# Two attention layers, each followed by a top-2 mixture-of-experts feed-forward

A Trainium2 kernel in raw Bass, and a series of changes to it. Each change is traced through the code, then its result is given.

Each engine runs its own hand-written instruction stream, and semaphores such as `qk_ps`, `qk_hi`, `qk_lo` and `qk_out` carry every order between the streams. Between the two layers a loop over `NC` = 8 chunks of 512 tokens has PE project K and Q into PSUM, ACT copy the fp16 high part into `qk16`, and DVE write the low part beside it. SP stores both parts to `qk_dram`, six stores per chunk, and `qk16` has two slots chosen by `c % 2`, so ACT waits on `qk_out` before it reuses a slot. Later SP loads chunks back into `k3`, `q3`, `kmask` and `qmask`, and PE, ACT and DVE run the attention tiles as a software pipeline over `g`, with Pool's part in a loop over `step`. Expert feed-forward loops stand before and after this part, with rows scattered by indirect DMA.

## The inputs

The reference program's inputs, by name, type and shape:

~~~text
x: float32 [64, 64, 128]
ctx_1024: float32 [64, 64, 128]
mask_Bx1x1xS2_bf1: bool [64, 1, 1, 64]
g_xattn: float32 [2]
g_ffn: float32 [2]
L0_xattn_Wq: float32 [128, 128]
L0_xattn_bq: float32 [128]
L0_xattn_Wqa: float32 [128, 16]
L0_xattn_bqa: float32 [16]
L0_xattn_Wk: float32 [128, 128]
L0_xattn_bk: float32 [128]
L0_xattn_Wka: float32 [128, 16]
L0_xattn_bka: float32 [16]
L0_xattn_Wv: float32 [128, 128]
L0_xattn_bv: float32 [128]
L0_xattn_Wt: float32 [128, 128]
L0_xattn_bt: float32 [128]
L0_xattn_Wp: float32 [128, 128]
L0_xattn_bp: float32 [128]
L0_ffn_W_router: float32 [128, 8]
L0_ffn_b_router: float32 [8]
L0_ffn_W1: float32 [8, 128, 512]
L0_ffn_b1: float32 [8, 512]
L0_ffn_W2: float32 [8, 512, 128]
L0_ffn_b2: float32 [8, 128]
L1_xattn_Wq: float32 [128, 128]
L1_xattn_Wk: float32 [128, 128]
L1_xattn_Wv: float32 [128, 128]
L1_xattn_Wo: float32 [128, 128]
L1_ffn_router_w: float32 [8, 128]
L1_ffn_w1: float32 [8, 128, 512]
L1_ffn_w2: float32 [8, 512, 128]
~~~

## The kernel

This version passes the check below. Parts that the changes do not touch are left out, as marked.

~~~python
from contextlib import ExitStack
import concourse.bass as bass
from concourse import mybir
ALU = mybir.AluOpType
ACT = mybir.ActivationFunctionType
F32 = mybir.dt.float32
F16 = mybir.dt.float16
U32 = mybir.dt.uint32
I32 = mybir.dt.int32
U8 = mybir.dt.uint8
AX = mybir.AxisListType.X
ds = bass.ds
P = 128
D = 128
SEQ = 64
NB = 64
NTOK = NB * SEQ
NT = NTOK // P
CT_TILES = 4
CHUNK = CT_TILES * P
NC = NTOK // CHUNK
NP = NC // 2
CB = CHUNK // SEQ
H, DH = 16, 8
HP = H // 2
HG = 4
E, FF, TOPK = 8, 512, 2
FC = FF // P
SLOTS = NTOK * TOPK
TILE = 256
CAP = NTOK + TILE
ROW16 = 2 * D + 2
TILES = (SLOTS // TILE + E, SLOTS // TILE)
FIX0 = E * CAP
XS_ROWS = E * CAP + E * TILE
DUMMY = SLOTS
Y_ROWS = SLOTS + 2 * E * TILE
WSCALE = 256.0
EPS = 1e-5
BIG = 3.0e38
QK_PARTS = ((0, 1, 0), (0, 0, 1))
QK_ROWS = 3 * HG * DH
QK_SCALE = (float(DH) ** -0.5, 1.0)
MASKED = -60000.0
STORED = 32
XS_LEAD = 8
def bc(ap, axis, n):
    shape = list(ap.shape)
    shape.insert(axis, n)
    return ap.unsqueeze(axis).broadcast_to(shape)
def build(nc, A, out):
    ctx = ExitStack()
    with ctx:
        def sb(name, shape, dt=F32):
            return ctx.enter_context(nc.sbuf_tensor(name, shape, dt))
        def sem(name):
            return ctx.enter_context(nc.semaphore(name))
        xs = [nc.dram_tensor(f"xs{l}", [XS_ROWS, ROW16], F16).ap() for l in range(2)]
        ys = [nc.dram_tensor(f"ys{l}", [Y_ROWS, D], F32).ap() for l in range(2)]
        qk_dram = [nc.dram_tensor(n, [NC, QK_ROWS, HG, CHUNK], F16).ap() for n in ("q_parts", "k_parts")]
        nmax_dram = nc.dram_tensor("max_rows", [2, HG, HG, HG * CHUNK], F16).ap()
        mask_dram = nc.dram_tensor("mask_row", [NT, P], F16).ap()
        X = sb("X", [P, NT, D])
        XN = sb("XN", [P, NT, D])
        W = sb("W", [P, 11, D])
        wq, wqT, wk, wkT, wv, wtT, wp, wq1T, wk1T, wv1T, wo1T = (W[:, i, :] for i in range(11))
        wa = sb("wa", [P, 2, H])
        wr = sb("wr", [P, 2, E])
# ... lines 69 to 136 left out
        WORK = int(109.5 * 1024)
# ... lines 138 to 205 left out
        PS = ctx.enter_context(nc.psum_tensor("PS", [P, 8, 512], F32))
        PF = PS[:, :, :].rearrange("p b n -> p (b n)")
        def banks(b, n):
            return PF[:, b * 512:b * 512 + n]
        w_in = sem("w_in")
        x_in = [sem(f"x_in{c}") for c in range(NC)]
# ... lines 212 to 243 left out
        xn3, x3t_ps, x3t_sb = sem("xn3"), sem("x3t_ps"), sem("x3t_sb")
        qk_ps, qk_hi, qk_lo = sem("qk_ps"), sem("qk_hi"), sem("qk_lo")
        qk_out = [sem(f"qk_out{u}") for u in range(2)]
        mask_rows, mask_T, mask_sb, mask_out = (sem(f"mask_{k}") for k in ("rows", "T", "sb", "out"))
        blank = sem("blank")
# ... lines 249 to 264 left out
        def expert_tiles(engine, l, step):
            for q in range(XS_LEAD):
                step(0, q)
            with engine.Fori(1, TILES[l] // XS_LEAD) as i:
                for q in range(XS_LEAD):
                    step(i, q)
        def tiles(c):
            return slice(c * CT_TILES, (c + 1) * CT_TILES)
        def cols(c):
            return slice(c * CHUNK, (c + 1) * CHUNK)
        def pair(p):
            return slice(2 * p * CT_TILES, (2 * p + 2) * CT_TILES)
        def slots(l, c):
            return tiles(c if l == 0 else c % 4)
        NW = 12
        QK_STORES = 6 * 16
        QK_LOADS = 3 + HG
        LEAD = 6
        G0, G1 = -LEAD - 2, NT + 12
        BANK_XT, BANK_LG, BANK_RANK = (2, 7), (3, 7), (6, 7)
        BANK_Q, BANK_K = (2, 5), (3, 6)
        LG0, RANK0, TOTAL0 = 256, 320, 384
        def chunk_at(g, lead):
            k, rest = divmod(g - lead, CT_TILES)
            return k if rest == 0 and 0 <= k < NC else None
        def pair_at(g, lead):
            k, rest = divmod(g - lead, 2 * CT_TILES)
            return k if rest == 0 and 0 <= k < NP else None
        @block.gpsimd
        def _(pool):
# ... lines 295 to 341 left out
            def scatter(l, c, parts=range(CT_TILES)):
                pool.wait_ge(rt[l]["packed"], c + 1)
                pool.wait_ge(rt[l]["ranked"], c // 2 + 1)
                for s in parts:
                    for k in range(TOPK):
                        T = c * CT_TILES + s
                        g.indirect_dma_start(xs[l], bass.IndirectOffsetOnAxis(adr_i[:, k, T:T + 1], 0),
                                             pack[:, c % 2, s, k, :], None).then_inc(scat[l][c % 2], 16)
            def experts(l):
                def step(i, q):
                    pool.wait_ge(ff["yrow"][q % 2], (i + before[l]) * (XS_LEAD // 2) + q // 2 + 1)
                    g.tensor_tensor(turn[:, q:q + 1], lane[0:1, :], lane[0:1, :], ALU.mult).then_inc(ff["turn"][0], 1)
                    for u in range(2):
                        g.indirect_dma_start(
                            ys[l], bass.IndirectOffsetOnAxis(xin[:, q, u, :].bitcast(U32)[:, D:D + 1], 0),
                            yrow[:, q, u, :], None).then_inc(ff["stored"][q], 16)
                expert_tiles(pool, l, step)
            for c in range(NC):
                scatter(0, c)
            experts(0)
            g.memset(kmask[:, 0, :, :, :], 0.0).then_inc(k_blank, 1)
            pool.wait_ge(x_ff[0], 1)
            g.memset(qmask[:, 0, :, :, :], 0.0).then_inc(q_blank, 1)
            g.memset(kmask[:, 1, :, :, :], 0.0).then_inc(k_blank, 1)
            g.memset(qmask[:, 1, :, :, :], 0.0).then_inc(q_blank, 1)
            pool.wait_ge(filled, 16 * (E + 1))
            for step in range(NT + 19):
                if step < NT:
                    pool.wait_ge(p_hi, step + 1)
                    if step >= 2:
                        pool.wait_ge(av_ps, step - 1)
                    g.tensor_tensor(p16[:, step % 2, 1, :], pexp[:, step % 2, :], p16[:, step % 2, 0, :],
                                    ALU.subtract).then_inc(p_lo, 1)
# ... lines 375 to 388 left out
        def y_rows(l, c):
            return ys[l][c * CHUNK * TOPK:(c + 1) * CHUNK * TOPK, :].rearrange("(s p k) d -> p s (k d)", p=P, k=TOPK)
        x_rows = A["x"].rearrange("(t p) d -> p t d", p=P)
        c_rows = A["ctx"].rearrange("(t p) d -> p t d", p=P)
        out_rows = out.rearrange("(t p) d -> p t d", p=P)
        @block.sync
        def _(sp):
# ... lines 396 to 434 left out
            def experts(l):
                def step(i, q):
                    wait(sp, ff["stored"][q], (i + before[l]) * STORED)
                    load_rows(sp, l, i * XS_LEAD + q, q)
                expert_tiles(sp, l, step)
                for q in range(XS_LEAD):
                    sp.wait_ge(ff["stored"][q], STORED * (before[l] + rounds[l]))
# ... lines 442 to 448 left out
                sp.dma_start(out_rows[:, t, :], X[:, t, :]).then_inc(stored, 16)
            experts(0)
            y_load(0, 0)
            y_load(0, 1)
            sp.wait_ge(mask_rows, 1)
            sp.dma_start(mask_dram, mask16[:]).then_inc(mask_out, 16)
            def blocks(dst, which, c, s_):
                for j in range(HG):
                    sp.dma_start(dst[j:QK_ROWS:HG, c % 2, j, :, :], qk_dram[which][c, j:QK_ROWS:HG]).then_inc(s_, 16)
            def load(c):
                u = c % 2
                sp.wait_ge(k_blank, u + 1)
                if c >= 2:
                    sp.wait_ge(s_ps, CT_TILES * (c - 1))
                if c >= 3:
                    sp.wait_ge(st_ps, CT_TILES * (c - 2))
                sp.dma_start(k3[0:QK_ROWS, c % 3, :, :], qk_dram[1][c]).then_inc(qk_in[u], 16)
                sp.dma_start(q3[0:QK_ROWS, u, :, :], qk_dram[0][c]).then_inc(qk_in[u], 16)
                blocks(kmask, 1, c, qk_in[u])
                row = mask_dram[tiles(c), :].rearrange("s p -> (s p)").unsqueeze(0).unsqueeze(1)
                sp.dma_start(kmask[96:97, u, :, :, :].rearrange("o j r n -> o (j r) n"),
                             row.broadcast_to([1, H, CHUNK])).then_inc(qk_in[u], 16)
            def load_blocks(c):
                sp.wait_ge(q_blank, c % 2 + 1)
                if c >= 2:
                    sp.wait_ge(st_ps, CT_TILES * (c - 1))
                blocks(qmask, 0, c, qm_in[c % 2])
            def load_max(c):
                sp.wait_ge(nT_sb, c + 1)
                if c >= 1:
                    sp.wait_ge(n_in, 16 * c)
                for term in range(2):
                    diag = nmax_dram[term].rearrange("j b n -> (j b) n")[0:HG * HG:HG + 1, :]
                    sp.dma_start(diag, nmaxT[64 * term:64 * term + 64, :]).then_inc(n_out, 16)
                if c >= 2:
                    sp.wait_ge(st_ps, CT_TILES * (c - 1))
                sp.wait_ge(n_out, 32 * (c + 1))
                sp.dma_start(qmask[96:104, c % 2, :, :, :].rearrange("p j r n -> p j (r n)"),
                             nmax_dram.rearrange("t j b n -> (t j) b n")).then_inc(n_in, 16)
# ... lines 488 to 491 left out
            for c in range(NC):
                if c == 0:
                    for ahead in (2, 3, 4, 5):
                        y_load(0, ahead)
                elif c % 2 == 0 and c + 5 < NC:
                    y_load(0, c + 4)
                    y_load(0, c + 5)
                for n, which in enumerate((1, 0)):
                    sp.wait_ge(qk_lo, 2 * c + n + 1)
                    for third, part in enumerate(QK_PARTS[which]):
                        rows = qk_dram[which][c, third * 32:(third + 1) * 32]
                        sp.dma_start(rows.rearrange("i r n -> r i n"), qk16[:, c % 2, which, part, :])\
                            .then_inc(qk_out[c % 2], 16)
                if c in (4, 5):
                    sp.wait_ge(qk_out[c % 2], QK_STORES * 3)
                    if c == 4:
                        sp.wait_ge(blank, 1)
                        sp.wait_ge(mask_out, 16)
                    load(c - 4)
            for u in range(2):
                sp.wait_ge(qk_out[u], QK_STORES * NC // 2)
            for c in range(NC):
                load_blocks(c)
                load_max(c)
                if c + 2 < NC:
                    load(c + 2)
                w1_load(c)
            sp.wait_ge(st_ps, NT)
            sp.wait_ge(w1_lo[1], E)
            sp.dma_start(w2[:].rearrange("p (e c d) -> p e c d", e=E, c=FC),
                         A["w2_1"].rearrange("e (c p) d -> p e c d", p=P)).then_inc(w2_in[1], 16)
            sp.wait_ge(table, 2)
            sp.wait_ge(fix_read, 16 * (E - 1))
# ... lines 525 to 536 left out
        def _(pe):
            t = nc.tensor
            def mm(o, lhsT, rhs, start=True, stop=True):
                return t.matmul(o, lhsT, rhs, start=start, stop=stop, skip_group_check=True)
            pe.wait_ge(w_in, 16 * NW)
            pe.wait_ge(consts, 1)
            pe.wait_ge(fold_in, 2)
            mm(PS[:, 4, 0:H], wqT, wa[:, 0, :])
            mm(PS[:, 4, D:2 * D], wtT, wp)
            mm(PS[:, 4, 2 * D:3 * D], wqT, wp)
            mm(PS[0:1, 5, 0:D], btq[:, 0:1], wp)
            mm(PS[:, 5, D:D + 1], wa32[:, 0, :, :].rearrange("p j h -> p (j h)"), bcol[:, 0:1]).then_inc(fold_ps, 1)
            def q_logits(c):
                pe.wait_ge(xt_done, c + 1)
                pe.wait_ge(fold_sb, 1)
                j = 32 * (c % 4)
                mm(PS[j:j + 32, 6 + c // 4, :], wqqa, xnT[:, cols(c)]).then_inc(soft["logits"], 1)
            for c in range(NC):
                pe.wait_ge(xn_done, c + 1)
# ... lines 556 to 569 left out
            def pooled(r, src, w):
# ... lines 571 to 575 left out
                for T in range(NT):
                    ins = mm(PF[:, 1024 + T * 32:1024 + (T + 1) * 32], src[:, T, :],
                             w2blk[:, T, :, :].rearrange("p b h -> p (b h)"))
                ins.then_inc(soft["pooled"], 1)
                pe.wait_ge(soft["pooled_sb"], r + 1)
                for i in range(2):
                    ins = mm(PS[:, 4 + i, :], w, xp[:, i * 512:(i + 1) * 512])
                ins.then_inc(soft["projected"], 1)
            pe.wait_ge(c_done, NC)
# ... lines 585 to 599 left out
            def values(c):
                pe.wait_ge(*((u_done, c - 1) if c >= 2 else (soft["head_prod"], 2)))
                mm(PS[:, 4 + c % 2, :], wv, ctT[:, cols(c)]).then_inc(v_ps, 1)
            def attended(c):
                pe.wait_ge(u_done, c + 1)
                if c >= 2:
                    pe.wait_ge(x1_done, c - 1)
                for s in range(CT_TILES):
                    o = PS[:, c % 2, s * D:(s + 1) * D]
                    T = c * CT_TILES + s
# ... lines 610 to 613 left out
            def route_transposed(l, c):
# ... lines 615 to 619 left out
                ins.then_inc(rt[l]["xT"], 1)
            def route_logits(l, c):
                pe.wait_ge(rt[l]["xT_sb"], c + 1)
                if c >= 1:
                    pe.wait_ge(rt[l]["lg"], c)
                for s in range(CT_TILES):
                    ins = mm(PS[:, BANK_LG[l], LG0 + s * E:LG0 + (s + 1) * E], rxt[:, s * P:(s + 1) * P], wr[:, l, :])
                ins.then_inc(rt[l]["logits"], 1)
            def route_rank(l, p):
                pe.wait_ge(rt[l]["mask"], p + 1)
                if p >= 1:
# ... lines 631 to 633 left out
                for s in range(2 * CT_TILES):
                    o = PS[:, BANK_RANK[l], RANK0 + s * E:RANK0 + (s + 1) * E]
                    mm(o, ones16[:], cum16[:], stop=False)
                    for b in range(s):
                        mm(o, ones16[:], sel16[:, t0 + b, :], start=False, stop=False)
                    ins = mm(o, tri16[:], sel16[:, t0 + s, :], start=False)
                ins.then_inc(rt[l]["rank"], 1)
            def route_total(l):
                pe.wait_ge(rt[l]["count"], NP)
                mm(PS[:, BANK_RANK[l], TOTAL0:TOTAL0 + E], ones16[:], cum16[:]).then_inc(total, 1)
            for p in range(NP + 1):
                for c in (2 * p, 2 * p + 1):
# ... lines 646 to 650 left out
                if p >= 1:
                    route_rank(0, p - 1)
                for c in (2 * p, 2 * p + 1):
                    if p < NP:
                        route_transposed(0, c)
                        route_logits(0, c)
            route_total(0)
            def experts(l):
                f, i0 = ff, before[l]
                pe.wait_ge(w1_lo[l], E)
                if l == 1:
                    pe.wait_ge(w2_in[1], 16)
                pe.wait_ge(table, l + 1)
                def gather(i, q):
                    v, m = q % 2, (i + i0) * (XS_LEAD // 2) + q // 2
                    pe.wait_ge(f["xin"][q], (i + i0) * 32 + 32)
                    wait(pe, f["xT_sb"][v], m)
                    o = PS[:, v, 0:TILE].bitcast(F16).rearrange("p (h u n) -> p h u n", h=2, u=2)
                    for u in range(2):
                        for h in range(2):
                            ins = t.transpose(o[:, h, u, :], xin[:, q, u, h * D:(h + 1) * D], ident16[:])
                    ins.then_inc(f["xT"][v], 1)
                def up(i, q, e):
                    v, m = q % 2, (i + i0) * (XS_LEAD // 2) + q // 2
                    pe.wait_ge(f["xT_sb"][v], m + 1)
                    wait(pe, f["hid"][v], m)
                    for c in range(FC):
                        o = PF[:, (2 + 2 * v) * 512 + c * TILE:(2 + 2 * v) * 512 + (c + 1) * TILE]
                        for k, (w, h) in enumerate(((w1h, 0), (w1h, 1), (w1l, 0))):
                            ins = mm(o, w[:, ds(e * FF + c * P, P)], xgT[:, v, h, :], start=k == 0, stop=k == 2)
                    ins.then_inc(f["up"][v], 1)
                def down(i, q, e):
                    v, m = q % 2, (i + i0) * (XS_LEAD // 2) + q // 2
                    pe.wait_ge(f["hid"][v], m + 1)
                    wait(pe, f["yrow"][v], m)
                    for u in range(2):
                        for c in range(FC):
                            ins = mm(PS[:, 6 + v, u * D:(u + 1) * D], hid[:, v, c, u * P:(u + 1) * P],
                                     w2[:, ds(e * FF + c * D, D)], start=c == 0, stop=c == FC - 1)
                    ins.then_inc(f["y"][v], 1)
                def expert(tile):
                    return pe.value_load(eidx_i[0:1, l, ds(tile, 1)], min_val=0, max_val=E - 1)
                def round_(i, first, last):
                    for q in range(XS_LEAD):
                        if q < XS_LEAD - 1:
                            gather(i, q + 1)
                        elif not last:
                            gather(i + 1, 0)
                        up(i, q, expert(i * XS_LEAD + q))
                        if q >= 1:
                            down(i, q - 1, expert(i * XS_LEAD + q - 1))
                        elif not first:
                            down(i - 1, XS_LEAD - 1, expert(i * XS_LEAD - 1))
                n = TILES[l] // XS_LEAD
                gather(0, 0)
                round_(0, True, False)
                with pe.Fori(1, n - 1) as i:
                    round_(i, False, False)
                round_(n - 1, False, True)
                down(n - 1, XS_LEAD - 1, expert(TILES[l] - 1))
            experts(0)
            pe.wait_ge(mask_rows, 1)
            t.transpose(PS[:, 4, 0:NT], mask_f[:], ident[0:NT, 0:NT]).then_inc(mask_T, 1)
            for c in range(NC):
                pe.wait_ge(xn3, c + 1)
                if c >= 2:
                    pe.wait_ge(x3t_sb, c - 1)
                for s in range(CT_TILES):
                    ins = t.transpose(PS[:, c % 2, s * P:(s + 1) * P], XN[:, c * CT_TILES + s, :], ident[:])
                ins.then_inc(x3t_ps, 1)
                if c >= 2:
                    pe.wait_ge(qk_lo, 2 * (c - 1))
                mm(PS[:, BANK_K[c % 2], :], wk1T, ctT[:, cols(c)]).then_inc(qk_ps, 1)
                pe.wait_ge(x3t_sb, c + 1)
                mm(PS[:, BANK_Q[c % 2], :], wq1T, xnT1[:, c % 2, :]).then_inc(qk_ps, 1)
            def scores(T):
                c, s = T // CT_TILES, T % CT_TILES
                if s == 0:
                    pe.wait_ge(qk_in[c % 2], 16 * QK_LOADS * (c // 2 + 1))
                if T >= 1:
                    pe.wait_ge(s_max, T)
                for b in range(2):
                    q_ = slice(s * P + b * SEQ, s * P + (b + 1) * SEQ)
                    for r in range(HG):
                        ins = mm(PF[b * SEQ:(b + 1) * SEQ, r * 256:(r + 1) * 256], q3[0:97, c % 2, r, q_],
                                 kmask[0:97, c % 2, :, r, q_])
                ins.then_inc(s_ps, 1)
            def scores_by_key(T):
# ... lines 739 to 744 left out
                for b in range(2):
                    q_ = slice(s * P + b * SEQ, s * P + (b + 1) * SEQ)
                    for r in range(HG):
                        ins = mm(PF[b * SEQ:(b + 1) * SEQ, 1024 + r * 256:1024 + (r + 1) * 256],
                                 k3[0:104, c % 3, r, q_], qmask[0:104, c % 2, :, r, q_])
                ins.then_inc(st_ps, 1)
            def weigh(T):
# ... lines 752 to 757 left out
                for hp in range(HP):
                    for k, (h, v) in enumerate(((0, v9h), (0, v9l), (1, v9h))):
                        ins = mm(PS[:, 4, hp * 36:(hp + 1) * 36], p16[:, T % 2, h, hp * P:(hp + 1) * P],
                                 v[:, c % 2, s, 2 * hp:2 * hp + 2, :, :].rearrange("p h b n -> p (h b n)"),
                                 start=k == 0, stop=k == 2)
# ... lines 763 to 770 left out
            def project_heads(T):
                pe.wait_ge(oT_sb, T + 1)
                if T >= 1:
                    pe.wait_ge(x3_done, T)
                mm(PS[:, 6, 0:D], oT[:, T % 2, :], wo1T).then_inc(o_ps, 1)
            pe.wait_ge(mask_sb, 1)
            for g in range(G0, G1):
                if 0 <= g < NT:
                    scores_by_key(g)
                if 0 <= g + LEAD < NT:
                    scores(g + LEAD)
                if 0 <= g - 2 < NT:
                    weigh(g - 2)
                if 0 <= g - 3 < NT:
                    heads_transposed(g - 3)
                if 0 <= g - 4 < NT:
                    project_heads(g - 4)
                k = pair_at(g, 17)
                if k is not None:
                    route_logits(1, 2 * k + 1)
                k = chunk_at(g, 3 - LEAD)
                if k is not None:
                    pe.wait_ge(n_ready, k + 1)
                    before_lg, before_rank = (g - 17) // 8 + 1, (g - 18) // 8 + 1
                    if before_lg >= 1:
                        pe.wait_ge(rt[1]["lg"], 2 * before_lg)
                    if before_rank >= 1:
                        pe.wait_ge(rt[1]["rank_read"], before_rank)
                    t.transpose(PS[:, 7, 0:P // 2].bitcast(F16), nmax16.rearrange("p k n -> p (k n)"), ident16[:])\
                        .then_inc(nT_ps, 1)
                k = chunk_at(g, -2)
                if k is not None:
                    pe.wait_ge(nT_sb, k + 1)
                    for s in range(CT_TILES):
                        T = k * CT_TILES + s
                        ins = mm(PS[:, 7, s * D:(s + 1) * D], ctT[:, T * P:(T + 1) * P], wv1T)
                    ins.then_inc(v9_ps, 1)
                k = pair_at(g, 18)
                if k is not None:
                    pe.wait_ge(v9_lo, min(2 * k + 6, NC))
                    route_rank(1, k)
                k = pair_at(g, 15)
                if k is not None:
                    pe.wait_ge(v9_lo, min(2 * k + 5, NC))
                    if k >= 1:
                        pe.wait_ge(rt[1]["rank_read"], k)
                    route_transposed(1, 2 * k)
                k = pair_at(g, 16)
                if k is not None:
                    route_logits(1, 2 * k)
                    pe.wait_ge(rt[1]["lg"], 2 * k + 1)
                    route_transposed(1, 2 * k + 1)
# ... lines 823 to 825 left out
        def _(act):
            a = nc.scalar
            act.wait_ge(w_in, 16 * NW)
            a.activation(gt[:], g4[:], ACT.Tanh).then_inc(gates, 1)
            for c in range(NC):
                act.wait_ge(xt_ps, c + 1)
                a.activation(xnT[:, cols(c)], PS[:, c % 2, :], ACT.Copy).then_inc(xt_done, 1)
                act.wait_ge(c_ps, c + 1)
                a.activation(ctT[:, cols(c)], PS[:, 2 + c % 2, :], ACT.Copy).then_inc(c_done, 1)
            def soft_steps(r):
                act.wait_ge(soft["shifted"], r + 1)
                a.activation(se, sl, ACT.Exp, scale=float(DH) ** -0.5).then_inc(soft["exp"], 1)
                act.wait_ge(soft["pooled"], r + 1)
                a.activation(xp, banks(2, 1024), ACT.Copy).then_inc(soft["pooled_sb"], 1)
            soft_steps(0)
            act.wait_ge(gsem["ps"], 1)
            act.wait_ge(consts, 1)
            a.activation(g32[:, :, 0:H], banks(2, 1024).rearrange("p (b h) -> p b h", h=H), ACT.Copy).then_inc(gsem["sb"], 1)
            soft_steps(1)
            def route_xT(l, c):
                act.wait_ge(rt[l]["xT"], c + 1)
                if c >= 1:
                    act.wait_ge(rt[l]["logits"], c)
                a.activation(rxt[:], PS[:, BANK_XT[l], :], ACT.Copy).then_inc(rt[l]["xT_sb"], 1)
            def route_exp(l, p):
                act.wait_ge(gap, l * NP + p + 1)
                a.activation(wexp[:, pair(p)], wdif[:, pair(p)], ACT.Exp).then_inc(gap_exp, 1)
            for p in range(NP):
# ... lines 854 to 856 left out
            def experts(l):
                f, i0 = ff, before[l]
                act.wait_ge(table, l + 1)
                def step(i, q):
                    v, m = q % 2, (i + i0) * (XS_LEAD // 2) + q // 2
                    act.wait_ge(f["up"][v], m + 1)
                    wait(act, f["y"][v], m)
                    b = 2 + 2 * v
                    if l == 0:
                        e = act.value_load(eidx_i[0:1, l, ds(i * XS_LEAD + q, 1)], min_val=0, max_val=E - 1)
                        for c in range(FC):
                            ins = a.activation(hid[:, v, c, :], PF[:, b * 512 + c * TILE:b * 512 + (c + 1) * TILE],
                                               ACT.Relu, bias=b1[:, ds(e * FC + c, 1)], scale=1 / WSCALE)
                    else:
                        ins = a.activation(hid[:, v, :, :].rearrange("p c n -> p (c n)"), banks(b, 1024),
                                           ACT.Gelu, scale=1 / WSCALE)
                    ins.then_inc(f["hid"][v], 1)
                expert_tiles(act, l, step)
            experts(0)
            act.wait_ge(mask_T, 1)
            a.activation(mask_bias[:], PS[:, 4, 0:NT], ACT.Copy).then_inc(mask_sb, 1)
            for c in range(NC):
                act.wait_ge(x3t_ps, c + 1)
                a.activation(xnT1[:, c % 2, :], PS[:, c % 2, :], ACT.Copy).then_inc(x3t_sb, 1)
                for n, (which, bank) in enumerate(((1, BANK_K), (0, BANK_Q))):
                    act.wait_ge(qk_ps, 2 * c + n + 1)
                    if c >= 2:
                        act.wait_ge(qk_out[c % 2], QK_STORES * (c // 2))
                    a.activation(qk16[:, c % 2, which, 0, :], PS[:, bank[c % 2], :], ACT.Copy, scale=QK_SCALE[which])\
                        .then_inc(qk_hi, 1)
            act.wait_ge(mask_sb, 1)
            for g in range(G0, G1):
                T = g
                if 0 <= T < NT:
                    act.wait_ge(st_ps, T + 1)
                    if T >= 2:
                        act.wait_ge(p_lo, T - 1)
                    a.activation(pexp[:, T % 2, :], banks(2, 1024), ACT.Exp, bias=mask_bias[:, T:T + 1]).then_inc(p_done, 1)
                T = g - 3
                if 0 <= T < NT:
                    act.wait_ge(oT_ps, T + 1)
                    if T >= 2:
                        act.wait_ge(o_ps, T - 1)
                    for h2 in range(2):
                        ph = slice(h2 * 64, h2 * 64 + 64)
# ... lines 902 to 906 left out
                if k is not None:
                    act.wait_ge(nT_ps, k + 1)
                    if k >= 1:
                        act.wait_ge(n_out, 32 * k)
                    a.activation(nmaxT, PS[:, 7, 0:P // 2].bitcast(F16), ACT.Copy).then_inc(nT_sb, 1)
                k = chunk_at(g, -2)
                if k is not None:
                    act.wait_ge(v9_ps, k + 1)
                    act.wait_ge(blank, 1)
                    if k >= 2:
                        act.wait_ge(av_ps, CT_TILES * (k - 1))
                    for hb in range(2):
                        ph = slice(hb * 64, hb * 64 + 64)
# ... lines 920 to 922 left out
                for half in range(2):
                    k = pair_at(g, 15 + half)
                    if k is not None:
                        route_xT(1, 2 * k + half)
                k = pair_at(g, 17)
                if k is not None:
                    route_exp(1, k)
            experts(1)
        @block.vector
        def _(dve):
            n = [0]
            v_ = nc.vector
            def link(ins):
                n[0] += 1
                ins.then_inc(dve_step, 1)
                dve.wait_ge(dve_step, n[0])
            def tt(o, x, y, op):
                return v_.tensor_tensor(o, x, y, op)
            def norm(t, slot, done):
                w = t.stop - t.start
# ... lines 943 to 956 left out
                for s in range(w):
                    T = t.start + s
# ... lines 959 to 962 left out
            def split_w1(l, raw, e):
                dve.wait_ge(w1_in[l][e % 2], 16 * (e // 2 + 1))
                o = slice(e * FF, (e + 1) * FF)
                link(v_.tensor_scalar(w1h[:, o], raw[:, e % 2, :], WSCALE, None, ALU.mult))
                v_.scalar_tensor_tensor(out=w1l[:, o], in0=raw[:, e % 2, :], scalar=WSCALE, in1=w1h[:, o],
                                        op0=ALU.mult, op1=ALU.subtract).then_inc(w1_lo[l], 1)
# ... lines 969 to 1048 left out
            def route_choose(l, p):
                t = pair(p)
                L = lg[:, t, :]
# ... lines 1052 to 1088 left out
            def route_weights(l, p):
                t = pair(p)
                dve.wait_ge(gap_exp, l * NP + p + 1)
                link(v_.tensor_scalar(wden[:, t], wexp[:, t], 1.0, None, ALU.add))
                link(v_.reciprocal(wden[:, t], wden[:, t]))
                g_ = gt[:, 2 + l:3 + l]
                v_.tensor_scalar(wgt[:, t, 0], wden[:, t], g_, None, ALU.mult)
                v_.scalar_tensor_tensor(out=wgt[:, t, 1], in0=wden[:, t], scalar=g_, in1=wexp[:, t], op0=ALU.mult, op1=ALU.mult)
            def route_table(l):
                nl = SLOTS // P if l == 1 else 2 * TILES[0]
                dve.wait_ge(total, l + 1)
                link(v_.tensor_copy(cnt[:], PS[:, BANK_RANK[l], TOTAL0:TOTAL0 + E]))
                if l == 0:
                    link(v_.tensor_scalar(cnt_s[:], cnt[:], float(TILE - 1), None, ALU.add))
                    link(v_.tensor_copy(cnt_i[:], cnt_s[:]))
                    link(v_.tensor_scalar(cnt_i[:], cnt_i[:], 8, 8, ALU.arith_shift_right, ALU.logical_shift_left))
                    link(v_.tensor_copy(cnt_s[:], cnt_i[:]))
                    link(tt(tail_f[:], cnt[:], expert_row[:], ALU.add))
                    v_.tensor_copy(tail_i[:], tail_f[:])
                else:
                    link(v_.tensor_copy(cnt_s[:], cnt[:]))
                link(v_.tensor_tensor_scan(incl[:], onesE[:], cnt_s[:], 0.0, ALU.mult, ALU.add))
                link(v_.tensor_scalar(jump[:], cnt_s[:], -1.0, float(CAP), ALU.mult, ALU.add))
                pos, row, er, B = pos128[:, 0:nl], row_f[:, 0:nl], er_f[:, 0:nl], big1[:, 0:nl, :]
                def count(B, at_, o_er, o_row, m):
                    link(tt(B, bc(incl[:], 1, m), bc(at_, 2, E), ALU.is_le))
                    if o_er is not None:
                        link(v_.tensor_reduce(o_er, B, AX, ALU.add))
                    if o_row is not None:
                        link(tt(B, B, bc(jump[:], 1, m), ALU.mult))
                        link(v_.tensor_reduce(o_row, B, AX, ALU.add))
                        link(tt(o_row, o_row, at_, ALU.add))
                count(B, pos, er, row, nl)
                if l == 0:
                    link(v_.tensor_scalar(fx_f[:, 0, 0:nl], er, float(E - 1), None, ALU.min))
                    v_.tensor_copy(eidx_i[:, 0, :], fx_f[:, 0, 0:nl].rearrange("p (j u) -> p j u", u=2)[:, :, 0])
                else:
                    last, er2, alt = fx_f[:, 0, 0:nl], fx_f[:, 1, 0:nl], fx_f[:, 2, 0:nl]
                    link(v_.tensor_scalar(last, pos, float(P - 1), None, ALU.add))
                    count(B, last, er2, None, nl)
                    link(tt(er2, er2, er, ALU.is_gt))
                    link(v_.tensor_scalar(alt, er, float(P), float(FIX0), ALU.mult, ALU.add))
                    link(tt(alt, alt, row, ALU.subtract))
                    link(tt(alt, alt, er2, ALU.mult))
                    link(tt(row, row, alt, ALU.add))
                    link(v_.tensor_copy(fixp_i[:], incl[:]))
                    link(v_.tensor_scalar(fixp_i[:], fixp_i[:], 7, 7, ALU.arith_shift_right, ALU.logical_shift_left))
                    link(v_.tensor_copy(fixp[:, 0, :], fixp_i[:]))
                    link(v_.tensor_scalar(fixp[:, 1, :], fixp[:, 0, :], float(SLOTS - P), lane[:, 0:1], ALU.min, ALU.add))
                    count(B[:, 0:E, :], fixp[:, 1, :], None, fixp[:, 2, :], E)
                    v_.tensor_copy(fixadr_i[:], fixp[:, 2, :])
                v_.tensor_copy(rows_i[:, 0:nl], row).then_inc(table, 1)
# ... lines 1141 to 1161 left out
            def parts_of_projection(c):
                for n, (which, bank) in enumerate(((1, BANK_K), (0, BANK_Q))):
                    dve.wait_ge(qk_hi, 2 * c + n + 1)
                    v_.scalar_tensor_tensor(out=qk16[:, c % 2, which, 1, :], in0=PS[:, bank[c % 2], :],
                                            scalar=QK_SCALE[which], in1=qk16[:, c % 2, which, 0, :],
                                            op0=ALU.mult, op1=ALU.subtract).then_inc(qk_lo, 1)
            def experts(l):
                f, i0 = ff, before[l]
                def parts(i, q):
                    v, m = q % 2, (i + i0) * (XS_LEAD // 2) + q // 2
                    dve.wait_ge(f["xT"][v], m + 1)
                    wait(dve, f["up"][v], m)
                    v_.tensor_copy(xgT[:, v, :, :].rearrange("p h n -> p (h n)"), PS[:, v, 0:TILE].bitcast(F16))\
                        .then_inc(f["xT_sb"][v], 1)
                def result(i, q):
                    v, m = q % 2, (i + i0) * (XS_LEAD // 2) + q // 2
                    dve.wait_ge(f["y"][v], m + 1)
                    if not (isinstance(i, int) and i + i0 == 0):
                        dve.wait_ge(f["turn"][0], (i + i0 - 1) * XS_LEAD + q + 1)
                        dve.wait_ge(f["stored"][q], (i + i0) * STORED)
                    y = PS[:, 6 + v, 0:2 * D].rearrange("p (u d) -> p u d", u=2)
                    if l == 0:
                        e = dve.value_load(eidx_i[0:1, l, ds(i * XS_LEAD + q, 1)], min_val=0, max_val=E - 1)
                        ins = tt(yrow[:, q, :, :], y, bc(b2b[:, ds(e * D, D)], 1, 2), ALU.add)
                    else:
                        ins = v_.tensor_copy(yrow[:, q, :, :], y)
                    ins.then_inc(f["yrow"][v], 1)
                def round_(i, first, last):
                    for q in range(XS_LEAD):
                        if q < XS_LEAD - 1:
                            parts(i, q + 1)
                        elif not last:
                            parts(i + 1, 0)
                        if q >= 1:
                            result(i, q - 1)
                        elif not first:
                            result(i - 1, XS_LEAD - 1)
                rounds_ = TILES[l] // XS_LEAD
                parts(0, 0)
                round_(0, True, False)
                with dve.Fori(1, rounds_ - 1) as i:
                    round_(i, False, False)
                round_(rounds_ - 1, False, True)
                result(rounds_ - 1, XS_LEAD - 1)
            def combine(l, c):
                dve.wait_ge(y_in[c % 2], 16 * (l * NC // 2 + c // 2 + 1))
                for k in range(TOPK):
                    for s in range(CT_TILES):
                        T = c * CT_TILES + s
                        ins = v_.scalar_tensor_tensor(out=X[:, T, :], in0=yc[:, c % 2, s, k, :],
                                                      scalar=wgt[:, T, k:k + 1], in1=X[:, T, :],
                                                      op0=ALU.mult, op1=ALU.add)
                    if k == 0:
                        link(ins)
                ins.then_inc(x_ff[l], 1)
            experts(0)
            dve.wait_ge(w_in, 16 * NW)
            link(v_.tensor_copy(mask_f[:], mask_u8[:]))
            v_.tensor_scalar(mask16[:], mask_f[:], -1.0, -MASKED, ALU.add, ALU.mult)
            link(v_.tensor_scalar(mask_f[:], mask_f[:], -1.0, None, ALU.add))
            v_.tensor_scalar(mask_f[:], mask_f[:], BIG, None, ALU.mult).then_inc(mask_rows, 1)
            v_.tensor_scalar(wo1T, wo1T, gt[:, 1:2], None, ALU.mult)
            link(v_.memset(cum16[:], 0.0))
            v_.memset(v9l, 0.0)
            link(v_.memset(v9h, 0.0))
            for hb in range(2):
                v_.memset(v9h[hb * 64:hb * 64 + 64, :, :, :, hb, DH:DH + 1].rearrange("p u s h n -> p (u s h) n"), 1.0)
            for p in range(NP):
                for c in (2 * p, 2 * p + 1):
# ... lines 1231 to 1241 left out
            for g in range(G0, G1):
                T = g - 5
# ... lines 1244 to 1246 left out
                T = g - 3
# ... lines 1248 to 1258 left out
                T = g + LEAD
# ... lines 1260 to 1273 left out
                T = g
# ... lines 1275 to 1280 left out
                if k is not None:
# ... lines 1282 to 1286 left out
                    ins.then_inc(v9_lo, 1)
                k = pair_at(g, 12)
                if k is not None:
                    dve.wait_ge(x3_done, 2 * CT_TILES * (k + 1))
                    route_norm(1, k)
                for half in range(2):
                    k = pair_at(g, 16 + half)
                    if k is not None:
                        route_lg(1, 2 * k + half)
                k = pair_at(g, 17)
                if k is not None:
                    route_choose(1, k)
                k = pair_at(g, 18)
                if k is not None:
                    route_rows(1, k)
                    route_pack(1, 2 * k)
                k = pair_at(g, 19)
                if k is not None:
                    route_pack(1, 2 * k + 1)
                    route_weights(1, k)
                k = chunk_at(g, 3)
                if k == 0:
                    for u in range(2):
                        dve.wait_ge(qk_out[u], QK_STORES * NC // 2)
                if k is not None:
                    split_w1(1, w1raw1, k)
            route_table(1)
            experts(1)
            for c in range(NC):
                combine(1, c)
_OUT = ((NB, SEQ, D), "float32")
def kernel(**inputs):
    import numpy as np
    import concourse.bacc as bacc
    from concourse.bass_utils import run_bass_kernel_spmd
    v = {k: np.ascontiguousarray(a) for k, a in inputs.items()}
    col = lambda a: a.reshape(D, 1)
    def by_group(a):
        z = np.zeros((4, 32), a.dtype)
        z[:, :H] = a
        return z.reshape(P, 1)
    def by_lane(w):
        return w.reshape(D, HG, HG, DH).transpose(0, 1, 3, 2).reshape(D, D)
    wo = v["L1_xattn_Wo"].T.reshape(HP, 2, DH, D).transpose(1, 0, 2, 3).reshape(D, D)
    arrays = {
# ... lines 1332 to 1348 left out
    for name, a in arrays.items():
        a = np.ascontiguousarray(a)
        feed[f"in_{name}"] = a
        A[name] = nc.dram_tensor(f"in_{name}", a.shape, mybir.dt.from_np(a.dtype), kind="ExternalInput").ap()
    out = nc.dram_tensor("out", (NTOK, D), F32, kind="ExternalOutput").ap()
    build(nc, A, out)
    r = run_bass_kernel_spmd(nc, [feed], core_ids=[0])
    return r.results[0]["out"].reshape(_OUT[0])
~~~

## The check

Each version is built for the chip and then run in the instruction-level simulator with its race detector on. The run must end, and the outputs must be finite and agree with the reference within bounds. A version can fail by a data race (a PSUM bank conflict among them), a semaphore race, a deadlock, NaN or inf, wrong values, a read of memory that it has not written, or a refusal by the build. The simulator fills memory that was never written with NaN and refuses most reads of bytes that still belong to an earlier tile.

## Change 1, to the kernel above

~~~diff
--- before.py
+++ after.py
@@ -48,7 +48,7 @@
     shape = list(ap.shape)
     shape.insert(axis, n)
     return ap.unsqueeze(axis).broadcast_to(shape)
-def build(nc, A, out):
+def build(nc, A, out, until=99):
     ctx = ExitStack()
     with ctx:
         def sb(name, shape, dt=F32):
@@ -277,7 +277,6 @@
         def slots(l, c):
             return tiles(c if l == 0 else c % 4)
         NW = 12
-        QK_STORES = 6 * 16
         QK_LOADS = 3 + HG
         LEAD = 6
         G0, G1 = -LEAD - 2, NT + 12
@@ -359,6 +358,8 @@
             for c in range(NC):
                 scatter(0, c)
             experts(0)
+            if until == 2:
+                return
             g.memset(kmask[:, 0, :, :, :], 0.0).then_inc(k_blank, 1)
             pool.wait_ge(x_ff[0], 1)
             g.memset(qmask[:, 0, :, :, :], 0.0).then_inc(q_blank, 1)
@@ -458,6 +459,8 @@
             def load(c):
                 u = c % 2
                 sp.wait_ge(k_blank, u + 1)
+                for which in range(2):
+                    sp.wait_ge(qk_out[which], 48 * (c + 1))
                 if c >= 2:
                     sp.wait_ge(s_ps, CT_TILES * (c - 1))
                 if c >= 3:
@@ -470,6 +473,8 @@
                              row.broadcast_to([1, H, CHUNK])).then_inc(qk_in[u], 16)
             def load_blocks(c):
                 sp.wait_ge(q_blank, c % 2 + 1)
+                for which in range(2):
+                    sp.wait_ge(qk_out[which], 48 * (c + 1))
                 if c >= 2:
                     sp.wait_ge(st_ps, CT_TILES * (c - 1))
                 blocks(qmask, 0, c, qm_in[c % 2])
@@ -501,15 +506,12 @@
                     for third, part in enumerate(QK_PARTS[which]):
                         rows = qk_dram[which][c, third * 32:(third + 1) * 32]
                         sp.dma_start(rows.rearrange("i r n -> r i n"), qk16[:, c % 2, which, part, :])\
-                            .then_inc(qk_out[c % 2], 16)
+                            .then_inc(qk_out[which], 16)
                 if c in (4, 5):
-                    sp.wait_ge(qk_out[c % 2], QK_STORES * 3)
                     if c == 4:
                         sp.wait_ge(blank, 1)
                         sp.wait_ge(mask_out, 16)
                     load(c - 4)
-            for u in range(2):
-                sp.wait_ge(qk_out[u], QK_STORES * NC // 2)
             for c in range(NC):
                 load_blocks(c)
                 load_max(c)
@@ -709,6 +711,8 @@
                 round_(n - 1, False, True)
                 down(n - 1, XS_LEAD - 1, expert(TILES[l] - 1))
             experts(0)
+            if until == 2:
+                return
             pe.wait_ge(mask_rows, 1)
             t.transpose(PS[:, 4, 0:NT], mask_f[:], ident[0:NT, 0:NT]).then_inc(mask_T, 1)
             for c in range(NC):
@@ -873,6 +877,8 @@
                     ins.then_inc(f["hid"][v], 1)
                 expert_tiles(act, l, step)
             experts(0)
+            if until == 2:
+                return
             act.wait_ge(mask_T, 1)
             a.activation(mask_bias[:], PS[:, 4, 0:NT], ACT.Copy).then_inc(mask_sb, 1)
             for c in range(NC):
@@ -881,7 +887,7 @@
                 for n, (which, bank) in enumerate(((1, BANK_K), (0, BANK_Q))):
                     act.wait_ge(qk_ps, 2 * c + n + 1)
                     if c >= 2:
-                        act.wait_ge(qk_out[c % 2], QK_STORES * (c // 2))
+                        act.wait_ge(qk_out[which], 48 * (c - 1))
                     a.activation(qk16[:, c % 2, which, 0, :], PS[:, bank[c % 2], :], ACT.Copy, scale=QK_SCALE[which])\
                         .then_inc(qk_hi, 1)
             act.wait_ge(mask_sb, 1)
@@ -1215,6 +1221,8 @@
                         link(ins)
                 ins.then_inc(x_ff[l], 1)
             experts(0)
+            if until == 2:
+                return
             dve.wait_ge(w_in, 16 * NW)
             link(v_.tensor_copy(mask_f[:], mask_u8[:]))
             v_.tensor_scalar(mask16[:], mask_f[:], -1.0, -MASKED, ALU.add, ALU.mult)
@@ -1306,8 +1314,8 @@
                     route_weights(1, k)
                 k = chunk_at(g, 3)
                 if k == 0:
-                    for u in range(2):
-                        dve.wait_ge(qk_out[u], QK_STORES * NC // 2)
+                    for which in range(2):
+                        dve.wait_ge(qk_out[which], 48 * NC)
                 if k is not None:
                     split_w1(1, w1raw1, k)
             route_table(1)
~~~

The change counts the `qk16` stores in `qk_out` per projection instead of per chunk parity, moves the SP waits on them into `load` and `load_blocks`, and adds early returns on `until`. Two things are to be checked: whether ACT's `48 * (c - 1)` guarantees that chunk `c - 2`'s stores have finished reading `qk16`, and whether `48 * (c + 1)` guarantees chunk `c`'s `qk_dram` rows have landed.

`qk16` has two slots, so at `c == 2` ACT's Copy into `qk16[:, c % 2, which, 0, :]` overwrites bytes that chunk 0's K stores read. In front of it the new wait asks for `qk_out[1] >= 48`. By then ACT has finished chunk 1, and SP can issue chunk 1's three K stores once `qk_lo` reaches 3. Six K stores, worth 96, can be in flight on `qk_out[1]`. The Trainium skill's page "DMA: Bandwidth & Descriptors" says that completion is not FIFO per issuing engine. Two stores of chunk 0 and one of chunk 1 also make 48, so the wait can pass while a chunk 0 store still reads the slot.

`load(0)` is called in SP's iteration 4, after 15 stores per projection, 240 on each semaphore, and asks for 48. `load_blocks(0)` asks for 48 of 384. Neither count proves that chunk 0's rows have landed. This second fault comes later: SP reaches `load(0)` only after `qk_lo` 10, which lies behind ACT's wait at chunk 2.

Verdict: it fails with a semaphore race.

Result: the version failed with a semaphore race.

~~~text
SemaphoreRace: Activation (I-11422) waits for semaphore $222 qk_out1 >= 48, which can be met by SP (I-1744) (incremented it to 16), SP (I-1745) (incremented it to 32), SP (I-1746) (incremented it to 48) and also by SP (I-1745) (incremented it to 32), SP (I-1746) (incremented it to 48), SP (I-1752) (incremented it to 64): on hardware the wait may pass after either.
~~~

## Change 2, to the kernel above

This one passes the check and is taken as given; some later changes start from it.

~~~diff
--- before.py
+++ after.py
@@ -508,8 +508,6 @@
                         sp.wait_ge(blank, 1)
                         sp.wait_ge(mask_out, 16)
                     load(c - 4)
-            for u in range(2):
-                sp.wait_ge(qk_out[u], QK_STORES * NC // 2)
             for c in range(NC):
                 load_blocks(c)
                 load_max(c)
~~~

## Change 3, on top of change 2

~~~diff
--- before.py
+++ after.py
@@ -48,7 +48,7 @@
     shape = list(ap.shape)
     shape.insert(axis, n)
     return ap.unsqueeze(axis).broadcast_to(shape)
-def build(nc, A, out):
+def build(nc, A, out, until=99):
     ctx = ExitStack()
     with ctx:
         def sb(name, shape, dt=F32):
@@ -277,7 +277,6 @@
         def slots(l, c):
             return tiles(c if l == 0 else c % 4)
         NW = 12
-        QK_STORES = 6 * 16
         QK_LOADS = 3 + HG
         LEAD = 6
         G0, G1 = -LEAD - 2, NT + 12
@@ -359,6 +358,8 @@
             for c in range(NC):
                 scatter(0, c)
             experts(0)
+            if until == 2:
+                return
             g.memset(kmask[:, 0, :, :, :], 0.0).then_inc(k_blank, 1)
             pool.wait_ge(x_ff[0], 1)
             g.memset(qmask[:, 0, :, :, :], 0.0).then_inc(q_blank, 1)
@@ -458,6 +459,8 @@
             def load(c):
                 u = c % 2
                 sp.wait_ge(k_blank, u + 1)
+                for which in range(2):
+                    sp.wait_ge(qk_out[which], 48 * (c + 1))
                 if c >= 2:
                     sp.wait_ge(s_ps, CT_TILES * (c - 1))
                 if c >= 3:
@@ -501,9 +504,8 @@
                     for third, part in enumerate(QK_PARTS[which]):
                         rows = qk_dram[which][c, third * 32:(third + 1) * 32]
                         sp.dma_start(rows.rearrange("i r n -> r i n"), qk16[:, c % 2, which, part, :])\
-                            .then_inc(qk_out[c % 2], 16)
+                            .then_inc(qk_out[which], 16)
                 if c in (4, 5):
-                    sp.wait_ge(qk_out[c % 2], QK_STORES * 3)
                     if c == 4:
                         sp.wait_ge(blank, 1)
                         sp.wait_ge(mask_out, 16)
@@ -707,6 +709,8 @@
                 round_(n - 1, False, True)
                 down(n - 1, XS_LEAD - 1, expert(TILES[l] - 1))
             experts(0)
+            if until == 2:
+                return
             pe.wait_ge(mask_rows, 1)
             t.transpose(PS[:, 4, 0:NT], mask_f[:], ident[0:NT, 0:NT]).then_inc(mask_T, 1)
             for c in range(NC):
@@ -871,6 +875,8 @@
                     ins.then_inc(f["hid"][v], 1)
                 expert_tiles(act, l, step)
             experts(0)
+            if until == 2:
+                return
             act.wait_ge(mask_T, 1)
             a.activation(mask_bias[:], PS[:, 4, 0:NT], ACT.Copy).then_inc(mask_sb, 1)
             for c in range(NC):
@@ -879,7 +885,7 @@
                 for n, (which, bank) in enumerate(((1, BANK_K), (0, BANK_Q))):
                     act.wait_ge(qk_ps, 2 * c + n + 1)
                     if c >= 2:
-                        act.wait_ge(qk_out[c % 2], QK_STORES * (c // 2))
+                        act.wait_ge(qk_out[which], 48 * (c - 1))
                     a.activation(qk16[:, c % 2, which, 0, :], PS[:, bank[c % 2], :], ACT.Copy, scale=QK_SCALE[which])\
                         .then_inc(qk_hi, 1)
             act.wait_ge(mask_sb, 1)
@@ -1213,6 +1219,8 @@
                         link(ins)
                 ins.then_inc(x_ff[l], 1)
             experts(0)
+            if until == 2:
+                return
             dve.wait_ge(w_in, 16 * NW)
             link(v_.tensor_copy(mask_f[:], mask_u8[:]))
             v_.tensor_scalar(mask16[:], mask_f[:], -1.0, -MASKED, ALU.add, ALU.mult)
@@ -1304,8 +1312,8 @@
                     route_weights(1, k)
                 k = chunk_at(g, 3)
                 if k == 0:
-                    for u in range(2):
-                        dve.wait_ge(qk_out[u], QK_STORES * NC // 2)
+                    for which in range(2):
+                        dve.wait_ge(qk_out[which], 48 * NC)
                 if k is not None:
                     split_w1(1, w1raw1, k)
             route_table(1)
~~~

The change counts the `qk16` stores in `qk_out` per projection rather than per chunk parity, rewrites the waits in `load`, ACT and DVE to match, and adds `until` returns. Two things are to be checked: whether `48 * (c + 1)` in `load` proves that chunk `c`'s `qk_dram` rows have landed, and whether ACT's `48 * (c - 1)` proves that chunk `c - 2`'s stores have finished reading `qk16`.

Each chunk adds 48 to `qk_out[1]` for K and 48 to `qk_out[0]` for Q. SP calls `load(0)` in iteration 4, right after that chunk's stores: 15 stores are then issued on each semaphore, 240 in all, against a threshold of 48. `load(2)` asks for 144 of 384. Among the loads, only `load(7)` asks for the whole 384. A sum of 48 out of 240 does not name its stores, so chunk 0's rows in `qk_dram` need not be there when `load(0)` reads them.

ACT meets the same weakness sooner, because SP gets to `load(0)` only behind `qk_lo` 10, after ACT's chunk 4 steps. At `c == 2` the first projection is K, and ACT waits for `qk_out[1] >= 48`. Chunk 0's three K stores supply 48. Chunk 1's three wait for `qk_lo >= 3`, which DVE gives after ACT's chunk 1 K Copy and which does not depend on this wait, so they can be in flight too, 96 together. One of them can stand in for an unfinished chunk 0 store, and ACT then overwrites slot 0 of `qk16` under that store's read.

Verdict: it fails with a semaphore race.

Result: the version failed with a semaphore race.

~~~text
SemaphoreRace: Activation (I-11406) waits for semaphore $222 qk_out1 >= 48, which can be met by SP (I-1744) (incremented it to 16), SP (I-1745) (incremented it to 32), SP (I-1746) (incremented it to 48) and also by SP (I-1745) (incremented it to 32), SP (I-1746) (incremented it to 48), SP (I-1752) (incremented it to 64): on hardware the wait may pass after either.
~~~

## Change 4, on top of change 2

~~~diff
--- before.py
+++ after.py
@@ -48,7 +48,7 @@
     shape = list(ap.shape)
     shape.insert(axis, n)
     return ap.unsqueeze(axis).broadcast_to(shape)
-def build(nc, A, out):
+def build(nc, A, out, until=99):
     ctx = ExitStack()
     with ctx:
         def sb(name, shape, dt=F32):
@@ -359,6 +359,8 @@
             for c in range(NC):
                 scatter(0, c)
             experts(0)
+            if until == 2:
+                return
             g.memset(kmask[:, 0, :, :, :], 0.0).then_inc(k_blank, 1)
             pool.wait_ge(x_ff[0], 1)
             g.memset(qmask[:, 0, :, :, :], 0.0).then_inc(q_blank, 1)
@@ -458,6 +460,8 @@
             def load(c):
                 u = c % 2
                 sp.wait_ge(k_blank, u + 1)
+                for which in range(2):
+                    sp.wait_ge(qk_out[which], 48 * (c + 1))
                 if c >= 2:
                     sp.wait_ge(s_ps, CT_TILES * (c - 1))
                 if c >= 3:
@@ -501,9 +505,8 @@
                     for third, part in enumerate(QK_PARTS[which]):
                         rows = qk_dram[which][c, third * 32:(third + 1) * 32]
                         sp.dma_start(rows.rearrange("i r n -> r i n"), qk16[:, c % 2, which, part, :])\
-                            .then_inc(qk_out[c % 2], 16)
+                            .then_inc(qk_out[which], 16)
                 if c in (4, 5):
-                    sp.wait_ge(qk_out[c % 2], QK_STORES * 3)
                     if c == 4:
                         sp.wait_ge(blank, 1)
                         sp.wait_ge(mask_out, 16)
@@ -707,6 +710,8 @@
                 round_(n - 1, False, True)
                 down(n - 1, XS_LEAD - 1, expert(TILES[l] - 1))
             experts(0)
+            if until == 2:
+                return
             pe.wait_ge(mask_rows, 1)
             t.transpose(PS[:, 4, 0:NT], mask_f[:], ident[0:NT, 0:NT]).then_inc(mask_T, 1)
             for c in range(NC):
~~~

The change makes the stores increment `qk_out[which]`, has `load` wait for `48 * (c + 1)` on both semaphores, and adds `until` returns on two engines. Two things are to be checked: whether ACT's wait on `qk_out[c % 2]` covers the store of each `qk16` half it overwrites, and whether the counts in `load` prove that chunk `c`'s `qk_dram` rows have landed.

ACT still waits for `qk_out[c % 2]` to reach `QK_STORES * (c // 2)`, while the stores now count by projection. At `c == 2` it asks for `qk_out[0] >= 96`: the Q stores of chunks 0 and 1 are 6 × 16 = 96, all that is issued, so this count is exact. It does not count chunk 0's K stores, whose slot ACT writes next, though no count is ambiguous yet. At `c == 3` ACT asks for `qk_out[1] >= 96`. Chunk 2's K values are already copied, so `qk_lo` can reach 5 and SP can issue three more K stores, 144 in all. Nothing holds these increments back until ACT's wait has passed. Five earlier stores and one of chunk 2 make 96.

`load(0)` asks for `qk_out[1] >= 48` when 15 K stores, 240, are issued, so it does not prove that chunk 0's K rows have landed. SP gets there behind `qk_lo` 10, after ACT's chunk 3 wait, so the ambiguous count at `c == 3` comes first.

Verdict: it fails with a semaphore race.

Result: the version failed with a semaphore race.

~~~text
SemaphoreRace: SP (I-1764) increments semaphore 222:qk_out1 from 96 to 112 and is not ordered after Activation (I-11414)'s wait for it >= 96, which can be met by SP (I-1744) (incremented it to 16), SP (I-1745) (incremented it to 32), SP (I-1746) (incremented it to 48), SP (I-1752) (incremented it to 64), SP (I-1753) (incremented it to 80), SP (I-1754) (incremented it to 96) and also by SP (I-1745) (incremented it to 32), SP (I-1746) (incremented it to 48), SP (I-1752) (incremented it to 64), SP (I-1753) (incremented it to 80), SP (I-1754) (incremented it to 96) and this update: on hardware the wait may pass after either.
~~~

## Change 5, to the kernel above

This one passes the check and is taken as given; later changes start from it.

~~~diff
--- before.py
+++ after.py
@@ -48,7 +48,7 @@
     shape = list(ap.shape)
     shape.insert(axis, n)
     return ap.unsqueeze(axis).broadcast_to(shape)
-def build(nc, A, out):
+def build(nc, A, out, until=99):
     ctx = ExitStack()
     with ctx:
         def sb(name, shape, dt=F32):
~~~

## Change 6, on top of change 5

~~~diff
--- before.py
+++ after.py
@@ -359,6 +359,8 @@
             for c in range(NC):
                 scatter(0, c)
             experts(0)
+            if until == 2:
+                return
             g.memset(kmask[:, 0, :, :, :], 0.0).then_inc(k_blank, 1)
             pool.wait_ge(x_ff[0], 1)
             g.memset(qmask[:, 0, :, :, :], 0.0).then_inc(q_blank, 1)
@@ -501,9 +503,8 @@
                     for third, part in enumerate(QK_PARTS[which]):
                         rows = qk_dram[which][c, third * 32:(third + 1) * 32]
                         sp.dma_start(rows.rearrange("i r n -> r i n"), qk16[:, c % 2, which, part, :])\
-                            .then_inc(qk_out[c % 2], 16)
+                            .then_inc(qk_out[which], 16)
                 if c in (4, 5):
-                    sp.wait_ge(qk_out[c % 2], QK_STORES * 3)
                     if c == 4:
                         sp.wait_ge(blank, 1)
                         sp.wait_ge(mask_out, 16)
@@ -709,6 +710,8 @@
                 round_(n - 1, False, True)
                 down(n - 1, XS_LEAD - 1, expert(TILES[l] - 1))
             experts(0)
+            if until == 2:
+                return
             pe.wait_ge(mask_rows, 1)
             t.transpose(PS[:, 4, 0:NT], mask_f[:], ident[0:NT, 0:NT]).then_inc(mask_T, 1)
             for c in range(NC):
@@ -873,6 +876,8 @@
                     ins.then_inc(f["hid"][v], 1)
                 expert_tiles(act, l, step)
             experts(0)
+            if until == 2:
+                return
             act.wait_ge(mask_T, 1)
             a.activation(mask_bias[:], PS[:, 4, 0:NT], ACT.Copy).then_inc(mask_sb, 1)
             for c in range(NC):
@@ -1215,6 +1220,8 @@
                         link(ins)
                 ins.then_inc(x_ff[l], 1)
             experts(0)
+            if until == 2:
+                return
             dve.wait_ge(w_in, 16 * NW)
             link(v_.tensor_copy(mask_f[:], mask_u8[:]))
             v_.tensor_scalar(mask16[:], mask_f[:], -1.0, -MASKED, ALU.add, ALU.mult)
~~~

The change makes the stores increment `qk_out[which]`, drops SP's wait before `load(c - 4)`, and adds `until` returns on four engines. Two things are to be checked: whether `load(0)` and `load(1)` read `qk_dram` only after the stores of those chunks have landed, and whether ACT's wait on `qk_out[c % 2]` covers the store of each `qk16` half it overwrites.

`load(0)` runs in SP's iteration 4, behind `k_blank`, `blank`, `mask_out` and `qk_lo` 10. Through `qk_lo` it follows ACT's chunk 4 wait, `qk_out[0] >= 192`: 12 Q stores of chunks 0 to 3, all that is issued, so the Q rows of chunks 0 and 1 have landed. For K, ACT's chunk 3 wait asks for 96 when 144 can be issued, and its chunk 5 wait, ahead of `load(1)`, asks for 192 when 240 can be. Neither proves the K rows that `load(0)` and `load(1)` read.

ACT's chunk 3 wait is the earlier break. It asks for `qk_out[1] >= 96`, which chunks 0 and 1 supply with six K stores. ACT has already copied chunk 2's K, so SP can issue that chunk's three K stores on `qk_lo >= 5`, unordered against the wait. The page "DMA: Bandwidth & Descriptors" of the Trainium skill says that completion is not FIFO per issuing engine. The first increment past 96 can replace a missing one.

Verdict: it fails with a semaphore race.

Result: the version failed with a semaphore race.

~~~text
SemaphoreRace: SP (I-1764) increments semaphore 222:qk_out1 from 96 to 112 and is not ordered after Activation (I-11400)'s wait for it >= 96, which can be met by SP (I-1744) (incremented it to 16), SP (I-1745) (incremented it to 32), SP (I-1746) (incremented it to 48), SP (I-1752) (incremented it to 64), SP (I-1753) (incremented it to 80), SP (I-1754) (incremented it to 96) and also by SP (I-1745) (incremented it to 32), SP (I-1746) (incremented it to 48), SP (I-1752) (incremented it to 64), SP (I-1753) (incremented it to 80), SP (I-1754) (incremented it to 96) and this update: on hardware the wait may pass after either.
~~~
